# A change to a kernel

A Trainium2 kernel in Tile for eight cores. Each change is traced through the code before it is run; then its result is given, and at the end why.

## The inputs

From the reference program:

~~~python
kernel_name = 'mk_adaln_d1_jaxref_r8_b2aa2c'
~~~

The reference program's inputs, by name, type and shape, before any split over the cores:

~~~text
L0_attn_x: bfloat16 [32, 256, 128]
L0_attn_W_qkv: bfloat16 [3072, 128]
L0_attn_b_qkv: bfloat16 [3072]
L0_attn_W_o: bfloat16 [128, 1024]
L0_attn_b_o: bfloat16 [128]
L0_ffn_gate_weight: bfloat16 [32, 128]
L0_ffn_gate_bias: bfloat16 [32]
L0_ffn_w_gate: bfloat16 [32, 128, 64]
L0_ffn_w_up: bfloat16 [32, 128, 64]
L0_ffn_w_down: bfloat16 [32, 64, 128]
L0_ffn_shared_w_gate: bfloat16 [128, 64]
L0_ffn_shared_w_up: bfloat16 [128, 64]
L0_ffn_shared_w_down: bfloat16 [64, 128]
L0_ffn_anchor_w_gate: bfloat16 [16, 128, 32]
L0_ffn_anchor_w_up: bfloat16 [16, 128, 32]
L0_ffn_anchor_w_down: bfloat16 [16, 32, 128]
L0_c: bfloat16 [32, 128]
L0_wmod: bfloat16 [128, 768]
~~~

## The kernel

This version passes the check below.

~~~python
from contextlib import ExitStack
from concourse import mybir
from concourse.kernels.custom_comms.mesh import tile_mesh_allgather_device
from concourse.kernels.custom_comms.operand import DstId, remote_transfer
from concourse.libnrt import PhysicalAddress
from concourse.replica_groups import get_dma_mask_from_physical, logical_to_physical_core_id
F32 = mybir.dt.float32
BF16 = mybir.dt.bfloat16
ACT = mybir.ActivationFunctionType
ALU = mybir.AluOpType
AX = mybir.AxisListType
NEG = -1.0e30
def input_shard_spec():
    ax = ("core_a", "core_b", "hbm")
    return {"L0_attn_x": (ax, None, None), "L0_c": (ax, None)}
def kernel(tc, ins, outs):
    nc = tc.nc
    x, out = ins["L0_attn_x"], outs[0]
    rg = [list(range(8))]
    V, A, G = nc.vector, nc.scalar, nc.gpsimd
    def mm(o, lhsT, rhs, start, stop):
        nc.tensor.matmul(o, lhsT=lhsT, rhs=rhs, start=start, stop=stop, skip_group_check=True)
    es = ExitStack()
    with es:
        cp = es.enter_context(tc.sbuf_pool(name="const", bufs=1))
        wk = es.enter_context(tc.sbuf_pool(name="work", bufs=2))
        pt = es.enter_context(tc.sbuf_pool(name="pt", bufs=4))
        def ct(shape, dt, name):
            return cp.tile(shape, dt, name=name)
        X = ct([128, 8, 128], BF16, "X")
        xv = x.rearrange("b (p k) d -> p b (k d)", k=2)
        Xv = X[:].rearrange("p (b k) d -> p b (k d)", k=2)
        c4 = ct([4, 128], BF16, "c4")
        nc.scalar.dma_start(out=c4[:], in_=ins["L0_c"][:, :])
        A.preload_act_table_set("natural_log_exp_and_others")
        nc.sync.dma_start(out=Xv[:, 0], in_=xv[:, 0])
        wmod = ct([128, 768], BF16, "wmod")
        nc.sync.dma_start(out=wmod[:], in_=ins["L0_wmod"][:, :])
        Wn = ct([128, 8, 384], BF16, "Wn")
        wsrc = ins["L0_attn_W_qkv"].rearrange("(j p c) D -> p j (c D)", p=128, c=3)
        nc.scalar.dma_start(out=Wn[:, 0:4], in_=wsrc[:, 0:4])
        nc.sync.dma_start(out=Xv[:, 1], in_=xv[:, 1])
        b8 = ct([8, 384], BF16, "b8")
        nc.sync.dma_start(out=b8[:], in_=ins["L0_attn_b_qkv"].rearrange("(j e) -> j e", j=8))
        nc.sync.dma_start(out=Wn[:, 4:8], in_=wsrc[:, 4:8])
        cwB = ct([128, 20, 1024], BF16, "cwB")
        brow = cwB[0:1, 0:3].rearrange("o a b -> o (a b)")
        nc.sync.dma_start(out=brow, in_=ins["L0_attn_b_qkv"].rearrange("(o e) -> o e", o=1))
        nc.sync.dma_start(out=Xv[:, 2:4], in_=xv[:, 2:4])
        Won = ct([128, 1024], BF16, "Won")
        nc.sync.dma_start(out=Won[:], in_=ins["L0_attn_W_o"][:, :])
        borow = ct([1, 128], BF16, "borow")
        nc.sync.dma_start(out=borow[:], in_=ins["L0_attn_b_o"].rearrange("(o e) -> o e", o=1))
        gwn = ct([32, 128], BF16, "gwn")
        nc.sync.dma_start(out=gwn[:], in_=ins["L0_ffn_gate_weight"][:, :])
        gb16 = ct([128, 32], BF16, "gb16")
        nc.sync.dma_start(
            out=gb16[:],
            in_=ins["L0_ffn_gate_bias"].rearrange("(o e) -> o e", o=1).to_broadcast([128, 32]),
        )
        ones = ct([128, 128], BF16, "ones")
        V.memset(ones[:], 1.0)
        ident = ct([128, 128], BF16, "ident")
        G.memset(ident[:], 1.0)
        G.affine_select(
            out=ident[:], in_=ident[:], pattern=[[1, 128]], compare_op=ALU.is_equal,
            fill=0.0, base=0, channel_multiplier=-1,
        )
        eps1 = ct([128, 1], F32, "eps1")
        V.memset(eps1[:], 1e-5)
        eps2 = ct([128, 1], F32, "eps2")
        V.memset(eps2[:], 1.1920929e-07)
        mhalf = ct([128, 4], F32, "mhalf")
        V.memset(mhalf[:], -0.5)
        one = ct([128, 1], F32, "one")
        V.memset(one[:], 1.0)
        mean = ct([128, 128], BF16, "mean")
        V.memset(mean[:], 1.0 / 128)
        maskM = ct([128, 4, 128], BF16, "maskM")
        G.memset(maskM[:], 0.0)
        G.affine_select(
            out=maskM[:], in_=maskM[:], pattern=[[0, 4], [1, 128]], compare_op=ALU.is_ge,
            fill=NEG, base=0, channel_multiplier=-1,
        )
        WqT = ct([128, 8, 128], BF16, "WqT")
        WkT = ct([128, 8, 128], BF16, "WkT")
        WvT = ct([128, 8, 128], BF16, "WvT")
        wvf = WvT[:].rearrange("p a b -> p (a b)")
        WoTb = ct([128, 4, 8, 128], BF16, "WoTb")
        bcol = ct([128, 8], BF16, "bcol")
        bv = ct([128, 1024], BF16, "bv")
        G.memset(bv[:], 0.0)
        sel = ct([128, 128], BF16, "sel")
        V.memset(sel[:], 0.0)
        V.memset(sel[0:1, :], 1.0)
        mod = ct([128, 6, 4], F32, "mod")
        gaB = ct([128, 4, 128], BF16, "gaB")
        bob = ct([1, 4, 128], BF16, "bob")
        dgb = ct([128, 4, 128], BF16, "dgb")
        gwT = ct([128, 32], BF16, "gwT")
        nT = ct([128, 1024], BF16, "nT")
        qes = ExitStack()
        qkp = qes.enter_context(tc.sbuf_pool(name="qkp", bufs=1))
        qT = qkp.tile([128, 8, 1024], BF16, name="qT")
        kT = qkp.tile([128, 8, 1024], BF16, name="kT")
        X1 = ct([128, 8, 128], F32, "X1")
        h2T = ct([128, 1024], BF16, "h2T")
        cwT = ct([48, 1024], BF16, "cwT")
        outS = ct([128, 8, 128], BF16, "outS")
        cwd = nc.dram_tensor("cwd", [48, 1024], BF16)
        wg = ct([128, 42 * 64], BF16, "wg")
        wu = ct([128, 42 * 64], BF16, "wu")
        wd = ct([128, 21, 128], BF16, "wd")
        mps = es.enter_context(tc.psum_pool(name="mps", bufs=2))
        mcur = [mps]
        es2 = ExitStack()
        vps = es2.enter_context(tc.psum_pool(name="vps", bufs=1))
        def mtile(shape, dt, name="m"):
            return mcur[0].tile(shape, dt, name=name, tag="m")
        def rsqrt_act(o, i, scale, eps):
            A.activation(o, i, ACT.Ln, bias=eps, scale=scale)
            A.activation(o, o, ACT.Exp, scale=-0.5)
        scT = ct([128, 2, 4], BF16, "scT")
        def warm(n):
            ps = vps.tile([128, 4, 128], F32, name="vp")
            for _ in range(n):
                mm(ps[:], ones[:], ones[:].unsqueeze(1).to_broadcast([128, 4, 128]), True, True)
        def mod_a():
            cps = mtile([128, 4], BF16)
            nc.tensor.transpose(cps[:], c4[:], ident[0:4, 0:4])
            sg = wk.tile([128, 4], F32, name="sg")
            A.activation(sg[:], cps[:], ACT.Exp, scale=-1.0)
            V.tensor_scalar(sg[:], sg[:], 1.0, None, ALU.add)
            V.reciprocal(sg[:], sg[:])
            scf = wk.tile([128, 4], F32, name="scf")
            V.tensor_tensor(scf[:], sg[:], cps[:], ALU.mult)
            V.tensor_copy(scT[:, 0], scf[:])
            V.tensor_tensor(scT[:, 1], scf[:], scT[:, 0], ALU.subtract)
        def mod_b():
            mp = mtile([128, 6, 4], F32)
            for j in range(6):
                for v in range(2):
                    mm(mp[:, j], wmod[:, j * 128:(j + 1) * 128], scT[:, v], j == 0 and v == 0, v == 1)
            V.tensor_copy(mod[:], mp[:])
            cv = mod[:].rearrange("p (a c) b -> p a c b", a=2)[:, :, 1]
            V.tensor_scalar(cv, cv, 1.0, None, ALU.add)
        woT = ct([128, 8, 128], BF16, "woT")
        def wo_gate(b):
            G.tensor_tensor(bob[:, b], borow[:], gaB[0:1, b], ALU.mult)
            V.tensor_tensor(WoTb[:, b], woT[:],
                            gaB[:, b].unsqueeze(1).to_broadcast([128, 8, 128]), ALU.mult)
        def gates():
            yield ("V", .6, "")
            gv = mod[:].rearrange("p (a c) b -> p a c b", a=2)[:, :, 2]
            gc = ct([128, 2, 4], F32, "gc")
            sgn = ct([128, 2, 4], F32, "sgn")
            V.tensor_scalar(sgn[:], gv, 0.0, 2.0, ALU.is_ge, ALU.mult)
            V.tensor_scalar(sgn[:], sgn[:], -1.0, None, ALU.add)
            V.tensor_tensor(gc[:], gv, sgn[:], ALU.mult)
            V.scalar_tensor_tensor(gc[:], gc[:], 0.25, sgn[:], ALU.max, ALU.mult)
            yield ("G", 3.0, "")
            dga = ct([128, 4, 128], BF16, "dga")
            for b in range(4):
                G.tensor_scalar(dga[:, b], ident[:], gc[:, 0, b:b + 1], 1.0, ALU.mult, ALU.mult)
            for b in range(4):
                G.tensor_scalar(dgb[:, b], ident[:], gc[:, 1, b:b + 1], 1.0, ALU.mult, ALU.mult)
            yield ("P", .27, "a")
            gp = mtile([128, 4, 128], F32)
            mm(gp[:], ones[:], dga[:], True, True)
            yield ("A", .48, "f")
            A.copy(gaB[:], gp[:])
            yield ("P", .55, "a")
            tp = mtile([128, 8, 128], BF16)
            for j in range(8):
                nc.tensor.transpose(tp[:, j], Won[:, j * 128:(j + 1) * 128], ident[:])
            yield ("A", .9, "f")
            A.copy(woT[:], tp[:])
            yield ("P", .05, "a")
            tp = mtile([128, 32], BF16)
            nc.tensor.transpose(tp[:], gwn[:], ident[0:32, 0:32])
            yield ("V", .1, "f")
            V.tensor_copy(gwT[:], tp[:])
            for b in range(4):
                yield ("V", .62, "")
                wo_gate(b)
        def ln1(b):
            late = b >= 2
            E = G if late else V
            yield ("V", .6, "")
            st = wk.tile([128, 2, 6], F32, name="st")
            mv = wk.tile([128, 2, 2], F32, name="mv")
            for k in range(2):
                V.bn_stats(st[:, k], X[:, 2 * b + k])
            for k in range(2):
                V.bn_aggr(mv[:, k], st[:, k])
            rs = wk.tile([128, 2], F32, name="rs")
            xh = wk.tile([128, 2, 128], BF16, name="xh")
            yield ("G" if late else "V", 2.6 if late else 1.1, "")
            if late:
                G.tensor_scalar(rs[:], mv[:, :, 1], 1e-5, 1.0, ALU.add, ALU.mult)
                G.tensor_tensor(rs[:], rs[:], mhalf[:, 0:2], ALU.pow)
            else:
                rsqrt_act(rs[:], mv[:, :, 1], 1.0, eps1[:])
            for k in range(2):
                E.tensor_scalar(xh[:, k], X[:, 2 * b + k], mv[:, k, 0:1], rs[:, k:k + 1],
                                ALU.subtract, ALU.mult)
            yield ("P", .14, "a")
            tp = mtile([128, 2, 128], BF16)
            for k in range(2):
                nc.tensor.transpose(tp[:, k], xh[:, k], ident[:])
            hT = wk.tile([128, 256], BF16, name="hT")
            hq = wk.tile([128, 256], BF16, name="hq")
            yield ("V", .32, "f")
            V.tensor_scalar(hT[:], tp[:].rearrange("p k t -> p (k t)"), mod[:, 1, b:b + 1], mod[:, 0, b:b + 1],
                            ALU.mult, ALU.add)
            yield ("G", .65, "") if late else ("V", .2, "")
            E.tensor_tensor(hq[:], hT[:], hT[:], ALU.mult)
            yield ("P", .14, "a")
            sq = mtile([128, 256], F32)
            mm(sq[:], mean[:], hq[:], True, True)
            rr = wk.tile([128, 256], F32, name="rr")
            yield ("A", .8, "f")
            rsqrt_act(rr[:], sq[:], 1.0, eps2[:])
            yield ("G", .65, "") if late else ("V", .34, "")
            E.tensor_tensor(
                nT[:, b * 256:b * 256 + 256].rearrange("f (p k) -> f k p", k=2),
                hT[:].rearrange("f (k p) -> f k p", k=2), rr[:].rearrange("f (k p) -> f k p", k=2), ALU.mult)
        def w_prep(c, W, g, eng):
            tp = mtile([128, 4, 128], BF16)
            for j in range(4):
                nc.tensor.transpose(tp[:, j], Wn[:, 4 * g + j, c * 128:(c + 1) * 128], ident[:])
            dst = W[:, 4 * g:4 * g + 4]
            if eng is A:
                A.copy(dst, tp[:])
            else:
                eng.tensor_copy(dst, tp[:])
        def bias_prep():
            tp = mtile([128, 8], BF16)
            nc.tensor.transpose(tp[:], b8[:].rearrange("j (p c) -> j c p", c=3)[:, 1], ident[0:8, 0:8])
            V.tensor_copy(bcol[:], tp[:])
        def wv_prep(g):
            yield ("P", .27, "a")
            tp = mtile([128, 4, 128], BF16)
            for j in range(4):
                nc.tensor.transpose(tp[:, j], Wn[:, 4 * g + j, 256:384], ident[:])
            yield ("V", .33, "f")
            wv = wvf.rearrange("p (g par j d) -> p g par j d", g=2, par=2, j=4)
            tv = tp[:].rearrange("p j (par d) -> p par j d", par=2)
            V.tensor_copy(wv[:, g], tv)
            bsrc = brow.rearrange("o (g j par d c) -> o g c par j d", g=2, j=4, par=2, c=3)
            bdst = bv[0:1, :].rearrange("o (g par j d) -> o g par j d", g=2, par=2, j=4)
            G.tensor_copy(bdst[:, g], bsrc[:, g, 2])
        def qk_mm(b, jj, c):
            W = (WqT, WkT)[c]
            ps = mtile([128, 2, 256], F32)
            for i in range(2):
                mm(ps[:, i], W[:, 2 * jj + i], nT[:, b * 256:b * 256 + 256], True, True)
            return ps
        def qk_ev(b, jj, c, ps):
            d = (qT, kT)[c][:, 2 * jj:2 * jj + 2, b * 256:b * 256 + 256]
            if c == 0:
                A.copy(d, ps[:])
            else:
                V.tensor_tensor(d, ps[:], bcol[:, 2 * jj:2 * jj + 2].unsqueeze(2).to_broadcast([128, 2, 256]),
                                ALU.add)
        def qk(b, jj, c):
            qk_ev(b, jj, c, qk_mm(b, jj, c))
        units = [(b, g, par) for b in range(4) for g in range(2) for par in range(2)]
        st_ = {}
        def scores(u, x):
            smm(u, x)
            smax(u, x)
        def smax(u, x):
            d = st_[u]
            n = d["n", x] = pt.tile([128, 4 if x == 2 else 2], F32, name="n%d" % x)
            V.tensor_reduce(n[:], d["s", x][:], AX.X, ALU.max, negate=True)
        def smm(u, x):
            b, g, par = units[u]
            P = slice(par * 64, par * 64 + 64)
            t0 = b * 256
            d = st_.setdefault(u, {})
            if x < 2:
                sp = d["s", x] = spp.tile([128, 2, 256], F32, name="sp", tag="sp")
                mm(sp[:, :, 0:128], ident[:], maskM[:, 0:2], True, False)
                for j in range(2):
                    i = 4 * g + 2 * x + j
                    mm(sp[:, j], kT[P, i, t0:t0 + 128], qT[P, i, t0:t0 + 256], False, True)
            else:
                sp = d["s", x] = spp.tile([128, 4, 128], F32, name="sp", tag="sp")
                mm(sp[:], ident[:], maskM[:], True, False)
                for i in range(4):
                    mm(sp[:, i], kT[P, 4 * g + i, t0 + 128:t0 + 256], qT[P, 4 * g + i, t0 + 128:t0 + 256],
                       False, True)
        def exps(u, x):
            d = st_[u]
            if x == 0:
                d["sm"] = pt.tile([128, 8], F32, name="sm")
                d["P0"] = pt.tile([128, 4, 256], BF16, name="P0")
            sm, n, sp = d["sm"], d["n", x], d["s", x]
            if x < 2:
                for j in range(2):
                    i = 2 * x + j
                    A.activation(d["P0"][:, i], sp[:, j], ACT.Exp, bias=n[:, j:j + 1], accum_out=sm[:, i:i + 1])
            else:
                P1 = d["P1"] = pt.tile([128, 4, 128], BF16, name="P1")
                for i in range(4):
                    A.activation(P1[:, i], sp[:, i], ACT.Exp, bias=n[:, i:i + 1], accum_out=sm[:, 4 + i:5 + i])
        def values(u):
            b, g, par = units[u]
            vp = vps.tile([128, 2, 256], F32, name="vp")
            vc = (2 * g + par) * 256
            t0 = b * 256
            for _ in range(1):
                mm(vp[:], ones[:], ones[:].unsqueeze(1).to_broadcast([128, 4, 128]), True, True)
            mm(vp[:], sel[:], bv[:, vc:vc + 256].unsqueeze(1).to_broadcast([128, 2, 256]), True, False)
            for k in range(2):
                mm(vp[:, k], nT[:, t0 + k * 128:t0 + k * 128 + 128], wvf[:, vc:vc + 256], False, True)
            st_.setdefault(u, {})["vp"] = vp
        def vscale(u):
            d = st_[u]
            r = pt.tile([128, 8], F32, name="r")
            V.reciprocal(r[:], d["sm"][:])
            Vs = pt.tile([128, 8, 64], BF16, name="Vs")
            V.tensor_tensor(Vs[:], d["vp"][:].rearrange("p k (i d) -> p (k i) d", d=64),
                            r[:].unsqueeze(2).to_broadcast([128, 8, 64]), ALU.mult)
            d["Vs"] = Vs
        zts = {}
        def zmm(u, ih):
            b, g, _ = units[u]
            if b not in zts:
                zts[b] = wk.tile([128, 8, 256], BF16, name="zT")
            zp = mtile([128, 2, 256], F32)
            for par, uu in ((0, u - 1), (1, u)):
                P = slice(par * 64, par * 64 + 64)
                d = st_[uu]
                for j in range(2):
                    i = 2 * ih + j
                    mm(zp[P, j], d["Vs"][:, i], d["P0"][:, i], j == 0, False)
                    mm(zp[P, j, 128:256], d["Vs"][:, 4 + i], d["P1"][:, i], False, True)
            return zp
        def zev(u, ih, zp, eng):
            b, g, _ = units[u]
            j0 = 4 * g + 2 * ih
            if eng is A:
                A.copy(zts[b][:, j0:j0 + 2], zp[:])
            else:
                V.tensor_copy(zts[b][:, j0:j0 + 2], zp[:])
        def outproj(b):
            yield ("P", .95, "a")
            zT = zts[b]
            yp = mtile([128, 2, 128], F32)
            for k in range(2):
                if k:
                    yield ("P", .95, "")
                mm(yp[:, k], ident[:], X[:, 2 * b + k], k == 0, False)
                mm(yp[:, k], ones[0:1, :], bob[:, b], False, False)
                for j in range(8):
                    mm(yp[:, k], zT[:, j].rearrange("f (p k) -> f k p", k=2)[:, k], WoTb[:, b, j], False, j == 7)
            sc.at("opmm%d" % b, sc.t["P"] + .2)
            yield ("A", .27, "f")
            A.copy(X1[:, 2 * b:2 * b + 2], yp[:])
            yield ("V", .65, "")
            src = X1[:, 2 * b:2 * b + 2]
            st = wk.tile([128, 2, 6], F32, name="st2")
            mv = wk.tile([128, 2, 2], F32, name="mv2")
            for k in range(2):
                V.bn_stats(st[:, k], src[:, k])
                V.bn_aggr(mv[:, k], st[:, k])
            rs = wk.tile([128, 2], F32, name="rs2")
            yield ("G", .9, "")
            G.tensor_scalar(rs[:], mv[:, :, 1], 1e-5, 1.0, ALU.add, ALU.mult)
            G.tensor_tensor(rs[:], rs[:], mhalf[:, 0:2], ALU.pow)
            yield ("V", .5, "")
            xh = wk.tile([128, 2, 128], BF16, name="xh2")
            for k in range(2):
                V.tensor_scalar(xh[:, k], src[:, k], mv[:, k, 0:1], rs[:, k:k + 1],
                                ALU.subtract, ALU.mult)
            yield ("P", .14, "a")
            tp = mtile([128, 2, 128], BF16)
            for k in range(2):
                nc.tensor.transpose(tp[:, k], xh[:, k], ident[:])
            yield ("V", .45, "f")
            V.tensor_scalar(h2T[:, b * 256:b * 256 + 256].rearrange("f (p k) -> f k p", k=2), tp[:],
                            mod[:, 4, b:b + 1], mod[:, 3, b:b + 1], ALU.mult, ALU.add)
            if b % 2:
                sc.at("h2T%d" % (b // 2), sc.t["V"] + .2)
                yield from router(b // 2)
        def router(hb):
            t0 = hb * 512
            yield ("P", .1, "a")
            lp = mtile([128, 4, 32], F32)
            for k in range(4):
                mm(lp[:, k], h2T[:, t0 + k * 128:t0 + (k + 1) * 128], gwT[:], k == 0, True)
            s = wk.tile([128, 4, 32], F32, name="s")
            yield ("A", .55 if hb == 0 else .16, "f")
            if hb == 0:
                A.activation(s[:], lp[:], ACT.Exp, scale=-1.0)
                A.activation(s[:], s[:], ACT.Ln, bias=one[:])
                A.activation(s[:], s[:], ACT.Exp, scale=-1.0)
                yield ("V", .9, "")
            else:
                A.activation(s[:], lp[:], ACT.Tanh, scale=0.5)
                yield ("V", 1.0, "")
                V.tensor_scalar(s[:], s[:], 0.5, 0.5, ALU.mult, ALU.add)
            scb = wk.tile([128, 4, 4, 8], F32, name="scb")
            scf = scb[:].rearrange("p k a b -> p k (a b)")
            V.tensor_tensor(scf, s[:], gb16[:].unsqueeze(1).to_broadcast([128, 4, 32]), ALU.add)
            m8 = wk.tile([128, 4, 4, 8], F32, name="m8")
            for k in range(4):
                for a in range(4):
                    V.max(m8[:, k, a], scb[:, k, a])
                if k == 1:
                    yield ("V", .95, "")
            gs = wk.tile([128, 4, 8], F32, name="gs")
            G.memset(gs[:], NEG)
            V.tensor_tensor(gs[:, :, 0:4], m8[:, :, :, 0], m8[:, :, :, 1], ALU.add)
            gm = wk.tile([128, 4, 8], F32, name="gm")
            yield ("V", 1.15, "")
            for k in range(4):
                V.max(gm[:, k], gs[:, k])
            pen = wk.tile([128, 4, 4], F32, name="pen")
            V.tensor_tensor(pen[:], gs[:, :, 0:4], gm[:, :, 1:2].to_broadcast([128, 4, 4]), ALU.is_ge)
            V.tensor_scalar(pen[:], pen[:], -1.0, 1.0e30, ALU.add, ALU.mult)
            msk = wk.tile([128, 4, 4, 8], F32, name="msk")
            mskf = msk[:].rearrange("p k a b -> p k (a b)")
            V.tensor_tensor(
                msk[:].rearrange("p k a b -> p (k a) b"), scb[:].rearrange("p k a b -> p (k a) b"),
                pen[:].rearrange("p k a -> p (k a)").unsqueeze(2).to_broadcast([128, 16, 8]), ALU.add)
            yield ("V", .45, "")
            t8 = wk.tile([128, 4, 8], F32, name="t8")
            for k in range(4):
                V.max(t8[:, k], mskf[:, k])
            yield ("V", .9, "")
            w = wk.tile([128, 4, 32], F32, name="w")
            V.tensor_tensor(w[:], mskf, t8[:, :, 5:6].to_broadcast([128, 4, 32]), ALU.is_ge)
            V.tensor_tensor(w[:], w[:], s[:], ALU.mult)
            ws = wk.tile([128, 4], F32, name="ws")
            V.tensor_reduce(ws[:], w[:], AX.X, ALU.add)
            yield ("V", .9, "")
            V.tensor_scalar(ws[:], ws[:], 1e-20, 5.0, ALU.add, ALU.mult)
            V.reciprocal(ws[:], ws[:])
            cw = wk.tile([128, 4, 48], BF16, name="cw")
            V.tensor_tensor(cw[:, :, 0:32], w[:], ws[:].unsqueeze(2).to_broadcast([128, 4, 32]), ALU.mult)
            yield ("V", .85, "")
            oh = wk.tile([128, 4, 16, 2], F32, name="oh")
            V.tensor_tensor(oh[:].rearrange("p k a b -> p k (a b)"), mskf,
                            t8[:, :, 0:1].to_broadcast([128, 4, 32]), ALU.is_ge)
            oh2 = wk.tile([128, 4, 16], F32, name="oh2")
            V.tensor_tensor(oh2[:], oh[:, :, :, 0], oh[:, :, :, 1], ALU.max)
            V.tensor_scalar(cw[:, :, 32:48], oh2[:], 0.1, None, ALU.mult)
            yield ("P", .27, "a")
            tp = mtile([48, 4, 128], BF16)
            for k in range(4):
                nc.tensor.transpose(tp[:, k], cw[:, k], ident[:])
            hs = slice(t0, t0 + 512)
            yield ("V", .35, "f")
            V.tensor_copy(cwT[:, hs], tp[:].rearrange("p k t -> p (k t)"))
            nc.sync.dma_start(out=cwd[:, hs], in_=cwT[:, hs])
            ev = cwd[0:32, hs].rearrange("(m e) t -> e m t", e=2)
            for m0 in range(0, 16, 4):
                for e in range(2):
                    nc.sync.dma_start(out=cwB[e * 64:(e + 1) * 64, m0:m0 + 4, hs],
                                      in_=ev[e, m0:m0 + 4].unsqueeze(0).to_broadcast([64, 4, 512]))
            for m in range(20):
                sc.at("cw%d_%d" % (hb, m), sc.t["V"] + 4.5 + .4 * m)
            av = cwd[32:48, hs].rearrange("(m e) t -> e m t", e=4)
            for e in range(4):
                nc.sync.dma_start(out=cwB[e * 32:(e + 1) * 32, 16:20, hs],
                                  in_=av[e].unsqueeze(0).to_broadcast([32, 4, 512]))
        def moe_weights():
            V.tensor_copy(wg[0:1, 0:1], nT[0:1, 0:1])
            V.tensor_copy(wu[0:1, 0:1], nT[0:1, 0:1])
            V.tensor_copy(wd[0:1, 0:16, 0:1], nT[0:1, 0:16].unsqueeze(2))
            for t, n in ((wg, "gate"), (wu, "up")):
                nc.sync.dma_start(out=t[:, 0:2048].rearrange("h (e i) -> h e i", i=64),
                                  in_=ins["L0_ffn_w_" + n].rearrange("e h i -> h e i"))
                nc.sync.dma_start(out=t[:, 2048:2560].rearrange("h (e i) -> h e i", i=32),
                                  in_=ins["L0_ffn_anchor_w_" + n].rearrange("e h i -> h e i"))
                nc.sync.dma_start(out=t[:, 2560:2624], in_=ins["L0_ffn_shared_w_" + n][:, :])
            nc.sync.dma_start(out=wd[:, 0:16],
                              in_=ins["L0_ffn_w_down"].rearrange("(m e) i h -> (e i) m h", e=2))
            nc.sync.dma_start(out=wd[:, 16:20],
                              in_=ins["L0_ffn_anchor_w_down"].rearrange("(m e) i h -> (e i) m h", e=4))
            nc.sync.dma_start(out=wd[0:64, 20], in_=ins["L0_ffn_shared_w_down"][:, :])
        class Sched:
            def __init__(self):
                self.t = {"P": 0.0, "A": 0.0, "V": 0.0, "G": 0.0}
                self.ev = {}
                self.ops = []
                self.rel = []
                self.held = {}
            def at(self, name, t):
                self.ev[name] = t
            def op(self, name, opts, deps=(), dl=0.0, m=""):
                self.ops.append([name, opts, list(deps), dl, m, None])
            def chain(self, name, gen, deps=(), dl=0.0, rest=None):
                self.step(name, gen, deps, dl, "", rest=rest)
            def step(self, name, gen, deps, dl, hold, last=0.0, rest=None):
                try:
                    eng, us, m = next(gen)[:3]
                except StopIteration:
                    self.ev[name] = last
                    return
                self.ops.append([name, [(eng, us, None)], list(deps), dl, m, (gen, hold, rest)])
            def run(self, until=None):
                while self.ops and not (until and all(u in self.ev for u in until)):
                    can = []
                    for o in self.ops:
                        name, opts, deps, dl, m, ch = o
                        if any(d not in self.ev for d in deps):
                            continue
                        r = max([self.ev[d] for d in deps], default=0.0)
                        if "a" in m:
                            if len(self.rel) >= 2:
                                if self.rel[-2] is None:
                                    continue
                                r = max(r, self.rel[-2])
                        _, k = min((max(self.t[p[0]], r) + (p[3] if len(p) > 3 else 0.0), k) for k, p in enumerate(opts))
                        can.append((max(self.t[opts[k][0]], r), dl - (12.0 if "f" in m else 0.0), o, k))
                    assert can, [o[0] for o in self.ops]
                    first = min(c[0] for c in can)
                    st, _, o, k = min((c for c in can if c[0] <= first + 0.3), key=lambda c: c[1])
                    name, opts, deps, dl, m, ch = o
                    eng, us, fn = opts[k][:3]
                    self.ops.remove(o)
                    self.t[eng] = st + us
                    done = st + us + 0.2
                    hold = None
                    if "a" in m:
                        self.rel.append(None)
                        hold = len(self.rel) - 1
                        self.held[name] = hold
                    if "f" in m:
                        key = name if name in self.held else name + ("mm",)
                        self.rel[self.held.pop(key)] = done
                    if ch:
                        self.ev[(name, "seg")] = done
                        self.step(name, ch[0], [(name, "seg")], dl + 0.3 if ch[2] is None else ch[2], hold, done)
                    else:
                        fn()
                        self.ev[name] = done
        sc = Sched()
        ET = mybir.EngineType
        man = es.enter_context(tc.manual_schedule(engines={ET.PE, ET.Activation, ET.DVE}))
        with tc.psum_pool(name="pro", bufs=5) as pro:
            mcur[0] = pro
            def go(gen, n):
                for _ in range(n):
                    next(gen, None)
            l0, l1 = ln1(0), ln1(1)
            warm(4)
            go(l0, 2)
            mod_a()
            go(l0, 1)
            warm(2)
            mod_b()
            go(l0, 1)
            w_prep(0, WqT, 0, A)
            go(l0, 2)
            w_prep(1, WkT, 0, V)
            go(l0, 1)
            bias_prep()
            go(l1, 2)
            go(l0, 1)
            warm(1)
            w_prep(0, WqT, 1, A)
            go(l0, 1)
            warm(2)
            mcur[0] = mps
        spp = es2.enter_context(tc.psum_pool(name="spp", bufs=5, reuse_waits="tile"))
        qk(0, 0, 0)
        qk(0, 0, 1)
        warm(1)
        qk(0, 1, 0)
        smm(0, 0)
        smax(0, 0)
        w_prep(1, WkT, 1, A)
        qk(0, 1, 1)
        warm(2)
        scores(0, 1)
        scores(0, 2)
        moe_weights()
        def l1rest():
            yield ("V", 1.1, "")
            next(l1)
            yield ("P", .14, "a")
            next(l1)
            yield ("V", .32, "f")
            next(l1)
            yield ("V", .2, "")
            next(l1)
            yield ("P", .14, "a")
            next(l1)
            yield ("A", .8, "f")
            next(l1)
            yield ("V", .34, "")
            next(l1, None)
        sc.t.update({"P": 1.6, "A": 0.0, "V": 2.8, "G": 0.0})
        for x in range(3):
            sc.at(("AS", x), 0.0)
            sc.at(("AM", x), (0.0, 1.5, 2.1)[x])
        for k in range(2):
            sc.at(("Q", 0, k, 0), 0.0)
            sc.at(("Q", 0, k, 1), 0.0)
        sc.at("ln0", 0.0)
        def T(u):
            return 4.4 * u
        sc.chain("ln1", l1rest(), dl=T(4) - 9)
        for g in range(2):
            sc.chain("wv%d" % g, wv_prep(g), deps=[("X", 3 * g)] if g else [], dl=T(2 * g) + 1.2)
        sc.chain("ln2", ln1(2), deps=[("X", 5)], dl=T(8) - 10)
        sc.chain("gates", gates(), deps=[("X", 7)], dl=T(6))
        sc.chain("ln3", ln1(3), deps=[("X", 16)], dl=T(12) - 10)
        def unit(u):
            b, g, par = units[u]
            n = u // 2
            box = {}
            if par == 0 and n > 0:
                for i in range(2):
                    for c in range(2):
                        def f(i=i, c=c):
                            box[i, c] = qk_mm(b, 2 * g + i, c)
                        def e(i=i, c=c):
                            qk_ev(b, 2 * g + i, c, box[i, c])
                        sc.op(("Q", n, i, c, "mm"), [("P", .3, f)],
                              ["ln%d" % b] + ([("X", 3 * (2 * n - 5 + i) + 1)] if 2 * n - 5 + i >= 0 else []),
                              dl=T(2 * n) - 7 + .45 * i, m="a")
                        sc.op(("Q", n, i, c), [(("A", .48, e) if c == 0 else ("V", .6, e))],
                              [("Q", n, i, c, "mm")], dl=T(2 * n) - 6.4 + .45 * i, m="f")
            z4 = [("Z", n - 2, ih, "mm") for ih in range(2)] if u >= 4 else []
            for x in range(3):
                k = 3 * u + x
                if u > 0:
                    qd = [("Q", n, i, c) for i in ((0,), (1,), (0, 1))[x] for c in range(2)]
                    sc.op(("AS", k), [("P", (.5, .5, .75)[x], lambda x=x: smm(u, x))],
                          qd + [("AS", k - 1)] + ([("X", k - 5)] if k > 4 else []), dl=T(u) - 1.6 + .9 * x)
                    sc.op(("AM", k), [("V", .6, lambda x=x: smax(u, x))], [("AS", k)], dl=T(u) - .8 + .9 * x)
                sc.op(("X", k), [("A", (.9, .9, 1.38)[x], lambda x=x: exps(u, x))],
                      [("AM", k)] + ([("X", k - 1)] if k else []) + z4, dl=T(u) + .9 * x)
            sc.op(("VP", u), [("P", .82, lambda: values(u))],
                  ["ln%d" % b, "wv%d" % g] + ([("VS", u - 1)] if u else []), dl=T(u) + 3.0)
            sc.op(("VS", u), [("V", .85, lambda: vscale(u))], [("X", 3 * u + 2), ("VP", u)], dl=T(u) + 3.4)
            if par == 1:
                for ih in range(2):
                    def zf(ih=ih):
                        box["z", ih] = zmm(u, ih)
                    def ze(eng, ih=ih):
                        return lambda: zev(u, ih, box["z", ih], eng)
                    sc.op(("Z", n, ih, "mm"), [("P", .5, zf)], [("VS", u), ("VS", u - 1)]
                          + (["opmm%d" % (b - 2)] if b > 1 else []), dl=T(u) + 5.5, m="a")
                    sc.op(("Z", n, ih), [("A", .48, ze(A)), ("V", .6, ze(V))], [("Z", n, ih, "mm")], dl=T(u) + 6, m="f")
        for u in range(16):
            unit(u)
        for b in range(4):
            sc.chain("op%d" % b, outproj(b), dl=min(T(4 * b + 4) + 14, T(16) - 2), rest=T(11) if b < 2 else T(16) - 2,
                     deps=["gates"] + (["op%d" % (b - 1)] if b % 2 else []) + [("Z", 2 * b + g, ih) for g in range(2) for ih in range(2)])
        sc.run(until=[("VS", 15)])
        qes.close()
        es2.close()
        lp = es.enter_context(tc.sbuf_pool(name="late", bufs=1, reuse_waits="tile"))
        every = [lp.tile([128, 8, 512], BF16, name=f"every{c}") for c in range(2)]
        def send(c):
            mine = outS[:, 4 * c:4 * c + 4].rearrange("p a b -> p (a b)")
            tile_mesh_allgather_device(tc, every[c][:], mine, "R p f -> S p R f", replica_groups=rg)
            put(c, 0, nc.sync)
            put(c, 1, nc.sync)
        ov = out.rearrange("(r c b) (p k) d -> c b p r (k d)", r=8, c=2, k=2)
        def put(c, bb, eng):
            eng.dma_start(out=ov[c, bb], in_=every[c][:, :, bb * 256:bb * 256 + 256])
        def send_rank0(c):
            mine = outS[:, 4 * c:4 * c + 4].rearrange("p a b -> p (a b)")
            with tc.collective(replica_groups=rg, shared_outs=[every[c][:]], sems=2) as cc:
                for arm in tc.SwitchCoreId([mybir.EngineType.Pool, mybir.EngineType.SP], n=256):
                    rank = arm.logical % 8
                    to = logical_to_physical_core_id(arm.logical - rank, arm.node_id_4, trn_type="TRN2")
                    mask = get_dma_mask_from_physical(arm.pa.phys, to)
                    pa = PhysicalAddress.from_phys(to)
                    for bb in range(2):
                        h = slice(bb * 256, bb * 256 + 256)
                        cc.remote_dma_fused([remote_transfer(
                            dst_ids=[DstId(rid=pa.rid, pnc=pa.pnc)], dma_engine_mask=mask,
                            remote_sem=cc.sems[bb].sem, src=mine[:, h], dst=every[c][:, rank, h])])
                    if rank == 0:
                        n = sum(bin(get_dma_mask_from_physical(
                            logical_to_physical_core_id(arm.logical + r, arm.node_id_4, trn_type="TRN2"),
                            to)).count("1") for r in range(8))
                        for bb in range(2):
                            h = slice(bb * 256, bb * 256 + 256)
                            cc.wait_inc(cc.sems[bb], n, acquire=[every[c][:, :, h]])
                            put(c, bb, nc.sync)
        lw = es.enter_context(tc.sbuf_pool(name="lw", bufs=6, reuse_waits="tile"))
        with tc.psum_pool(name="oup", bufs=1, reuse_waits="tile") as op_, tc.psum_pool(name="gup", bufs=2, reuse_waits="tile") as gp, tc.psum_pool(name="uup", bufs=3, reuse_waits="tile") as up:
            items = [(c, m) for c in range(2) for m in [20] + list(range(20))]
            acc = {}
            def item(i):
                c, m = items[i]
                hs = slice(c * 512, c * 512 + 512)
                n = 64 if m == 20 else 128
                d = {}
                def f_g():
                    d["g"] = gp.tile([128, 512], F32, name="g_")
                    if i < 4:
                        mm(d["g"][:], ones[:], ones[:].unsqueeze(1).to_broadcast([128, 4, 128]), True, True)
                    mm(d["g"][0:n], wg[:, m * 128:m * 128 + n], h2T[:, hs], True, True)
                def f_u():
                    d["u"] = up.tile([128, 512], F32, name="u_")
                    mm(d["u"][0:n], wu[:, m * 128:m * 128 + n], h2T[:, hs], True, True)
                def f_s():
                    d["s"] = lw.tile([128, 512], BF16, name="s_")
                    A.activation(d["s"][0:n], d["g"][0:n], ACT.Silu)
                def f_c():
                    d["us"] = lw.tile([128, 512], BF16, name="us")
                    A.copy(d["us"][0:n], d["u"][0:n])
                    sc.op(("M", i), [("V", .36, lambda: f_m("us"))], [("C", i), ("S", i)], dl=B + .9)
                def f_cv():
                    f_m("u")
                    sc.at(("M", i), sc.t["V"] + .1)
                def f_m(k):
                    d["a"] = lw.tile([128, 512], BF16, name="a_")
                    V.tensor_tensor(d["a"][0:n], d[k][0:n], d["s"][0:n], ALU.mult)
                def f_w(eng):
                    def f():
                        d["a2"] = lw.tile([128, 512], BF16, name="a2")
                        eng.tensor_tensor(d["a2"][:], d["a"][:], cwB[:, m, hs], ALU.mult)
                    return f
                def f_d():
                    if m == 20:
                        acc[c] = op_.tile([128, 512], F32, name="op")
                    mm(acc[c][:], wd[0:n, m], d["a" if m == 20 else "a2"][0:n], m == 20, m == 19)
                def dep(k, x):
                    return [(k, x)] if x >= 0 else []
                B = T(16) + 3 + .8 * i
                h2 = ["op%d" % (2 * c), "h2T%d" % c]
                sc.op(("G", i), [("P", .27, f_g)], h2 + dep("G", i - 1) + dep("S", i - 2), dl=B)
                sc.op(("U", i), [("P", .27, f_u)], h2 + dep("U", i - 1) + dep("C", i - 3), dl=B + .05)
                sc.op(("S", i), [("A", .5, f_s)], [("G", i)] + dep("D", i - 6) + dep("S", i - 1), dl=B + .3)
                sc.op(("C", i), [("A", .48, f_c, .5), ("V", .62, f_cv)], [("U", i), ("S", i)] + dep("C", i - 1),
                      dl=B + .5)
                if m < 20:
                    sc.op(("W", i), [("G", 1.12, f_w(G), 1.2 if i > 38 else 0.0), ("V", .38, f_w(V), .4)], [("M", i), "cw%d_%d" % (c, m)],
                          dl=B + 1.2)
                sc.op(("D", i), [("P", .27, f_d)], [("W", i) if m < 20 else ("M", i)] + dep("D", i - 1)
                      + (["FO0"] if c else []), dl=B + 2.2)
            def fo_(c):
                def f():
                    box["fo", c] = wk.tile([128, 512], BF16, name="fo")
                    A.copy(box["fo", c][:], acc[c][:])
                return f
            def fp_(c):
                def f():
                    fp = box["fp", c] = mtile([128, 4, 128], F32)
                    for t in range(4):
                        fv = box["fo", c][:, t // 2 * 256:t // 2 * 256 + 256].rearrange("f (p k) -> f k p", k=2)
                        mm(fp[:, t], fv[:, t % 2], dgb[:, 2 * c + t // 2], t == 0, True)
                return f
            def os_(c):
                def f():
                    V.tensor_tensor(outS[:, 4 * c:4 * c + 4], box["fp", c][:], X1[:, 4 * c:4 * c + 4], ALU.add)
                    (send, send_rank0)[c](c)
                return f
            box = {}
            for i in range(len(items)):
                item(i)
            for c in range(2):
                sc.op("FO%d" % c, [("A", .48, fo_(c))], [("D", 21 * c + 20)], dl=0.0)
                sc.op(("FP", c, "mm"), [("P", .3, fp_(c))], ["FO%d" % c], dl=0.0, m="a")
                sc.op(("FP", c), [("V", .6, os_(c))], [("FP", c, "mm")], dl=0.0, m="f")
            sc.run()
~~~

## The check

Each version is built for the chip and then run in the instruction-level simulator with its race detector on. The run must end, and the outputs must be finite and agree with the reference within bounds. A version can fail by a data race, a semaphore race, a deadlock, NaN or inf, wrong values, a read of memory that it has not written, or a refusal by the build. The simulator fills memory that was never written with NaN and refuses most reads of bytes that still belong to an earlier tile. Tile gives a tile its slot at its first write; tiles of one tag take their slots in the order in which the code first writes them, while other ready work may be reordered; a deadlock over slots is found when the kernel is built. The race detector takes semaphore waits and drains, with what follows from them, as order. Queue order serves between TensorE's matmuls and transposes, except in the row-tile case below; on another engine it does not order a compute instruction's write after an earlier compute instruction's read, whatever the distance. It also counts as data races, when nothing orders them, two engines on one PSUM bank and 32-partition quadrant, reads included; two matmuls from different row tiles of one tiling mode into one bank and quadrant; and two Pool instructions in which different Q7 cores both read or both write the same 16 partitions, the cores being counted from each operand's start partition. A wait on an engine's compute instruction covers its earlier compute instructions. Most reads of SBUF or PSUM bytes last written under another tensor's name are refused, padding included.

## Change 1, to the kernel above

~~~diff
--- before.py
+++ after.py
@@ -397,57 +397,66 @@
                 A.activation(s[:], lp[:], ACT.Exp, scale=-1.0)
                 A.activation(s[:], s[:], ACT.Ln, bias=one[:])
                 A.activation(s[:], s[:], ACT.Exp, scale=-1.0)
-                yield ("V", .9, "")
+                yield ("G", .3, "")
             else:
                 A.activation(s[:], lp[:], ACT.Tanh, scale=0.5)
-                yield ("V", 1.0, "")
+                yield ("V", .65, "")
                 V.tensor_scalar(s[:], s[:], 0.5, 0.5, ALU.mult, ALU.add)
+            E, e = (G, "G") if hb == 0 else (V, "V")
             scb = wk.tile([128, 4, 4, 8], F32, name="scb")
             scf = scb[:].rearrange("p k a b -> p k (a b)")
-            V.tensor_tensor(scf, s[:], gb16[:].unsqueeze(1).to_broadcast([128, 4, 32]), ALU.add)
+            E.tensor_tensor(scf, s[:], gb16[:].unsqueeze(1).to_broadcast([128, 4, 32]), ALU.add)
+            gs = wk.tile([128, 4, 8], F32, name="gs")
+            G.memset(gs[:], NEG)
             m8 = wk.tile([128, 4, 4, 8], F32, name="m8")
             for k in range(4):
+                if k % 2 == 0:
+                    yield ("V", .65, "")
                 for a in range(4):
                     V.max(m8[:, k, a], scb[:, k, a])
-                if k == 1:
-                    yield ("V", .95, "")
-            gs = wk.tile([128, 4, 8], F32, name="gs")
-            G.memset(gs[:], NEG)
-            V.tensor_tensor(gs[:, :, 0:4], m8[:, :, :, 0], m8[:, :, :, 1], ALU.add)
+            yield (e, .25, "")
+            E.tensor_tensor(gs[:, :, 0:4], m8[:, :, :, 0], m8[:, :, :, 1], ALU.add)
             gm = wk.tile([128, 4, 8], F32, name="gm")
-            yield ("V", 1.15, "")
+            yield ("V", .35, "")
             for k in range(4):
                 V.max(gm[:, k], gs[:, k])
+            yield (e, .8, "")
             pen = wk.tile([128, 4, 4], F32, name="pen")
-            V.tensor_tensor(pen[:], gs[:, :, 0:4], gm[:, :, 1:2].to_broadcast([128, 4, 4]), ALU.is_ge)
-            V.tensor_scalar(pen[:], pen[:], -1.0, 1.0e30, ALU.add, ALU.mult)
+            E.tensor_tensor(pen[:], gs[:, :, 0:4], gm[:, :, 1:2].to_broadcast([128, 4, 4]), ALU.is_ge)
+            E.tensor_scalar(pen[:], pen[:], -1.0, 1.0e30, ALU.add, ALU.mult)
             msk = wk.tile([128, 4, 4, 8], F32, name="msk")
             mskf = msk[:].rearrange("p k a b -> p k (a b)")
-            V.tensor_tensor(
+            E.tensor_tensor(
                 msk[:].rearrange("p k a b -> p (k a) b"), scb[:].rearrange("p k a b -> p (k a) b"),
                 pen[:].rearrange("p k a -> p (k a)").unsqueeze(2).to_broadcast([128, 16, 8]), ALU.add)
             yield ("V", .45, "")
             t8 = wk.tile([128, 4, 8], F32, name="t8")
             for k in range(4):
                 V.max(t8[:, k], mskf[:, k])
-            yield ("V", .9, "")
+            yield (e, .6, "")
             w = wk.tile([128, 4, 32], F32, name="w")
-            V.tensor_tensor(w[:], mskf, t8[:, :, 5:6].to_broadcast([128, 4, 32]), ALU.is_ge)
-            V.tensor_tensor(w[:], w[:], s[:], ALU.mult)
+            E.tensor_tensor(w[:], mskf, t8[:, :, 5:6].to_broadcast([128, 4, 32]), ALU.is_ge)
+            E.tensor_tensor(w[:], w[:], s[:], ALU.mult)
+            oh = wk.tile([128, 4, 16, 2], F32, name="oh")
+            oh2 = wk.tile([128, 4, 16], F32, name="oh2")
+            cw = wk.tile([128, 4, 48], BF16, name="cw")
+            def anchors():
+                E.tensor_tensor(oh[:].rearrange("p k a b -> p k (a b)"), mskf,
+                                t8[:, :, 0:1].to_broadcast([128, 4, 32]), ALU.is_ge)
+                E.tensor_tensor(oh2[:], oh[:, :, :, 0], oh[:, :, :, 1], ALU.max)
+                E.tensor_scalar(cw[:, :, 32:48], oh2[:], 0.1, 1.0, ALU.mult, ALU.mult)
+            if hb == 0:
+                anchors()
+            yield ("V", .75, "")
             ws = wk.tile([128, 4], F32, name="ws")
             V.tensor_reduce(ws[:], w[:], AX.X, ALU.add)
-            yield ("V", .9, "")
             V.tensor_scalar(ws[:], ws[:], 1e-20, 5.0, ALU.add, ALU.mult)
             V.reciprocal(ws[:], ws[:])
-            cw = wk.tile([128, 4, 48], BF16, name="cw")
-            V.tensor_tensor(cw[:, :, 0:32], w[:], ws[:].unsqueeze(2).to_broadcast([128, 4, 32]), ALU.mult)
-            yield ("V", .85, "")
-            oh = wk.tile([128, 4, 16, 2], F32, name="oh")
-            V.tensor_tensor(oh[:].rearrange("p k a b -> p k (a b)"), mskf,
-                            t8[:, :, 0:1].to_broadcast([128, 4, 32]), ALU.is_ge)
-            oh2 = wk.tile([128, 4, 16], F32, name="oh2")
-            V.tensor_tensor(oh2[:], oh[:, :, :, 0], oh[:, :, :, 1], ALU.max)
-            V.tensor_scalar(cw[:, :, 32:48], oh2[:], 0.1, None, ALU.mult)
+            yield (e, .3, "")
+            E.tensor_tensor(cw[:, :, 0:32], w[:], ws[:].unsqueeze(2).to_broadcast([128, 4, 32]), ALU.mult)
+            if hb == 1:
+                yield ("V", .85, "")
+                anchors()
             yield ("P", .27, "a")
             tp = mtile([48, 4, 128], BF16)
             for k in range(4):
~~~

### Trace

1. The diff in order, all inside `router(hb)`:
   - The segment after the three activations for `hb == 0` becomes `yield ("G", .3, "")`. For `hb == 1` the V cost falls to .65.
   - `E, e = (G, "G") if hb == 0 else (V, "V")` picks the engine for the add into `scb`.
   - The `gs` tile and `G.memset(gs[:], NEG)` move ahead of the sixteen `V.max` calls. Those now have yields at k = 0 and k = 2.
   - The sum into `gs[:, :, 0:4]`, `pen`, `msk` and `w` move to E, with yields between them.
   - `oh`, `oh2` and `cw` are declared earlier. `anchors()` writes `cw[:, :, 32:48]`, before the weights for hb 0 and after them for hb 1. The scale is now `0.1, 1.0, ALU.mult, ALU.mult`.
   - `ws` is formed in one V segment, then E writes `cw[:, :, 0:32]`.
   - No tag, shape, PSUM tile, DMA or semaphore is renamed.

2. Can the Python bookkeeping break on the new yields? `Sched.t` holds `"G": 0.0`, and `step` takes `next(gen)[:3]`, so `("G", .3, "")` is a valid segment. `ln1` already yields "G" for late blocks. The `"a"`/`"f"` pairs are `("P", .1, "a")` with `("A", ..., "f")`, and `("P", .27, "a")` with `("V", .35, "f")`. The diff puts nothing between either pair, so `held[name]` is filled and popped exactly as before. The two-bank rotation of `mps` keeps one hold per `mtile`. `E` is assigned once per generator, so the closure `anchors` sees this generator's engine even when two chains interleave. This holds.

3. Is every Pool operand in reach? For hb 0 the Pool operands are `s`, `gb16`, `scb`, `m8`, `gs`, `gm`, `pen`, `msk`, `t8`, `w`, `oh`, `oh2`, `ws` and `cw`. All come from `wk` or `cp`, which are SBUF pools. The PSUM tile `lp` is read only by `A.activation(s[:], lp[:], ...)`, and the closing `tp` is read by V. The Trainium skill's page "PSUM — Partial Sum Buffer" bars GpSimd from PSUM, and no moved line touches it.

4. Are the operand forms legal on Pool?
   - The add into `scb` takes fp32 `s` and bf16 `gb16` broadcast to [128, 4, 32]. A bf16 and fp32 pair on Pool already occurs in late `ln1`, with `hT` and `rr` into `nT`.
   - The `gs` sum reads `m8[:, :, :, 0]`: [128, 4, 4] with steps 32 and 8, two free dims.
   - The `msk` add is [128, 16, 8] with `pen` at step 0.
   - `oh[:, :, :, 0]` is [128, 4, 16] at step 2.
   - Every operand starts at partition 0 and fits in three dims.
   - The operations are add, mult, max and `is_ge`. Pool in this code runs `pow`, `mult`, and a compare inside `affine_select`. An elementwise `is_ge` through `tensor_tensor` on Pool is new. The GPSIMD page describes that instruction as an ordinary software loop in fp32; the Trainium skill does not list compare operations one by one. A small doubt about the build remains.

5. Is each byte written before its first read, hb 0? G writes all of `scb`, then V.max fills `m8[:, k, a]` for k = 0..3, a = 0..3, all 16 groups of 8. The memset fills `gs` columns 0..7 and the sum overwrites 0..3. `V.max(gm[:, k], gs[:, k])` then reads eight values, four of them NEG. `gm[:, :, 1:2]` is the second largest. `pen`, `msk`, `t8` and `w` follow in dependency order. `cw` gets columns 32..47 from `anchors` and 0..31 from the weights, so the transpose of `cw[:, k]` sees all 48. For hb 1 the order of those two writes is swapped and the union is the same.

6. Does the engine handoff leave an unordered pair? The chain crosses A→G (`s`), G→V (`scb`), V→G (`m8`), G→V (`gs`), V→G (`gm`), G→V (`msk`), V→G (`t8`), G→V (`w`), V→G (`ws`) and G→PE (`cw`). All are Tile tiles without a critical section, so each RAW and WAW pair is tracked and given a wait. Pool to Pool pairs, such as memset then sum on `gs` or `pen` twice in place, need a wait only where another core wrote the partitions read. Every operand starts at partition 0, so core k serves 16k..16k+15 of all of them. No two cores share a slice.

7. Can slots or the manual order lock up? PE, Activation and DVE run in traced order and Pool is free. The tags `scb`, `m8`, `gs`, `gm`, `pen`, `msk`, `t8`, `w`, `ws`, `cw`, `oh` and `oh2` are written twice in all, by hb 0 and hb 1, and `wk` has bufs=2. Each instance has its own slot and no write waits for a release. `scf` in `router` is a view of `scb`, not the tile of `mod_a`. Every V instruction depends only on Pool work traced before it, and Pool's work depends only on earlier V or A lines, so the traced order itself is a valid execution.

8. Could the altered timing starve shared tags? `st2`, `mv2`, `rs2` and `xh2` have two slots, used in turn by op0..op3. op1 waits for op0 and op3 waits for op2. op3's first write reuses op1's slot, whose last reader sits before op1's router. op3 also needs `("Z", 7, ih)` from unit 15, while op1 has `rest=T(11)` = 48.4 and becomes ready after unit 7. Its segments therefore come out long before op3. The changed costs are fractions of a microsecond.

9. Do values move? Adds and compares are fp32 on both engines. `pen` is 0 or -1e30, as before. `oh2` is 0 or 1, and 0.1·1.0 rounds to the same bf16. The threshold `t8[:, :, 5:6]` comes from the same `mskf` that it is compared with, so `is_ge` selects the same six experts. `cwd` and `cwB` read the finished `cwT` as before.

10. Weighing: the memory, ordering and slot questions close on printed lines. The riskiest new access is Pool's `is_ge` against `t8`, ordered by Tile's wait on `V.max(t8[:, k], mskf[:, k])`. The only remaining doubt is whether the build takes that compare on Pool. The forecast is a pass, with refusal by the build as the distant alternative.

Verdict before the run: it passes the check (chance of passing: 88 in 100).

### Result

The version was refused by the build.

~~~text
AssertionError: tensor_tensor on nc.gpsimd: is_ge with in0 dt.float32, in1 dt.float32 and out dt.float32 has no Pool-engine datapath: with a floating-point out the Pool engine runs only pow, or add, subtract and mult on floating-point inputs (neuron-cc: NCC_IBIR766 "the Pool engine only supports pow/add/subtract/mult for float TensorTensor", or NCC_IXCG966 / NCC_IXCG083 when in0 is a 32- or 64-bit integer); use nc.vector.tensor_tensor
~~~

## Trying a fix

The build refuses `tensor_tensor` on `nc.gpsimd` with `is_ge` and three dt.float32 operands: for a float output Pool runs only pow, add, subtract and mult. Step 4 left this open as a small doubt. For `hb == 0` the change sets `E` to `G`, so the compare into `pen` is the first such line traced. The compares into `w` and `oh` repeat the slip, and `ALU.max` into `oh2` is outside the allowed list too, though step 4 counts it as usable. A repair can give these four instructions to the Vector engine. The adds into `scb`, `gs` and `msk`, the products into `w` and `cw`, and the `tensor_scalar` lines of add and mult can stay on Pool, which keeps the offload.

~~~diff
--- before.py
+++ after.py
@@ -418,10 +418,10 @@
             E.tensor_tensor(gs[:, :, 0:4], m8[:, :, :, 0], m8[:, :, :, 1], ALU.add)
             gm = wk.tile([128, 4, 8], F32, name="gm")
-            yield ("V", .35, "")
+            yield ("V", .45, "")
             for k in range(4):
                 V.max(gm[:, k], gs[:, k])
-            yield (e, .8, "")
             pen = wk.tile([128, 4, 4], F32, name="pen")
-            E.tensor_tensor(pen[:], gs[:, :, 0:4], gm[:, :, 1:2].to_broadcast([128, 4, 4]), ALU.is_ge)
+            V.tensor_tensor(pen[:], gs[:, :, 0:4], gm[:, :, 1:2].to_broadcast([128, 4, 4]), ALU.is_ge)
+            yield (e, .6, "")
             E.tensor_scalar(pen[:], pen[:], -1.0, 1.0e30, ALU.add, ALU.mult)
             msk = wk.tile([128, 4, 4, 8], F32, name="msk")
@@ -434,18 +434,18 @@
             for k in range(4):
                 V.max(t8[:, k], mskf[:, k])
-            yield (e, .6, "")
             w = wk.tile([128, 4, 32], F32, name="w")
-            E.tensor_tensor(w[:], mskf, t8[:, :, 5:6].to_broadcast([128, 4, 32]), ALU.is_ge)
-            E.tensor_tensor(w[:], w[:], s[:], ALU.mult)
+            V.tensor_tensor(w[:], mskf, t8[:, :, 5:6].to_broadcast([128, 4, 32]), ALU.is_ge)
             oh = wk.tile([128, 4, 16, 2], F32, name="oh")
             oh2 = wk.tile([128, 4, 16], F32, name="oh2")
             cw = wk.tile([128, 4, 48], BF16, name="cw")
             def anchors():
-                E.tensor_tensor(oh[:].rearrange("p k a b -> p k (a b)"), mskf,
+                V.tensor_tensor(oh[:].rearrange("p k a b -> p k (a b)"), mskf,
                                 t8[:, :, 0:1].to_broadcast([128, 4, 32]), ALU.is_ge)
-                E.tensor_tensor(oh2[:], oh[:, :, :, 0], oh[:, :, :, 1], ALU.max)
+                V.tensor_tensor(oh2[:], oh[:, :, :, 0], oh[:, :, :, 1], ALU.max)
                 E.tensor_scalar(cw[:, :, 32:48], oh2[:], 0.1, 1.0, ALU.mult, ALU.mult)
             if hb == 0:
                 anchors()
+            yield (e, .4, "")
+            E.tensor_tensor(w[:], w[:], s[:], ALU.mult)
             yield ("V", .75, "")
             ws = wk.tile([128, 4], F32, name="ws")
~~~

No `is_ge` or `max` is left in a Pool `tensor_tensor`; in `router` Pool keeps only add and mult there. The new handoffs on `pen`, `w`, `oh` and `oh2` are accesses to whole tiles that Tile orders, with two slots for two blocks. The shifted yields only reorder independent segments, and the traced order stays executable. What remains is a second build rule on a Pool `tensor_scalar` or mixed dtypes, which `ln1` and `gates` already exercise, or a fault that depends on the new order. Chance of passing: 88 in 100.

The patched version passed the check.

The run confirms that the build takes the add and mult lines left on Pool and that the new order passes the check; the patched version was not run on a chip. The patch cures the fault. It gives up three compares and the maximum on Pool for `hb == 0`. No try tested its two hunks or the four moved instructions singly. The forecast's sentence on new handoffs is false for `oh`: its write and its reads all stand on V, and `oh2` reads the halves `oh[:, :, :, 0]` and `oh[:, :, :, 1]`.

## Why change 1 failed

The deciding rule is the build's list of float `tensor_tensor` operations on Pool, and it comes from the refusal itself. What protected these lines before the change is that all four stood on `nc.vector` for both values of `hb`: `V.tensor_tensor(pen[:], ...)` and its counterparts for `w`, `oh` and `oh2`.

On a chip. The build refuses this version, so no program exists and nothing reaches a chip.

The trace in hindsight. Step 4 went wrong. It saw that "An elementwise `is_ge` through `tensor_tensor` on Pool is new" and kept only "A small doubt", after reasoning from a page that walks through a `TENSOR_TENSOR` add. That a loop can add says nothing about whether the build takes a compare.

The precedents it named do not cover the case: the compare inside `affine_select` is another instruction, and `pow` and `mult` are other operations. Its list also left out `ALU.add` and `ALU.subtract`, which late `ln1` runs on Pool through `tensor_scalar`. It included max among the operations of the moved lines without asking about it, although no Pool line of the passing kernel uses it. Every `tensor_tensor` and `tensor_scalar` call printed there on Pool uses add, subtract, mult or pow, and every `is_ge` through either stands on V. That pattern was visible before the run.

Step 9 leaned on the same assumption: "Adds and compares are fp32 on both engines." Step 10 named the right doubt but weighed it as distant. Steps 3 and 5 hold on the printed lines. Step 7 says that Pool's work "depends only on earlier V or A lines". That leaves out the DMA into `gb16` and Pool's own earlier writes, such as those of `scb` and `pen`; all of these are traced earlier too, so its conclusion stands. Step 6 reaches a sound conclusion because Tile tracks the pairs, but its sentence that Pool to Pool pairs need a wait only where another core wrote the partitions read is too narrow: by the check, queue order on Pool does not order a write after an earlier read.

To carry over. When a change moves elementwise work to Pool, check each `tensor_tensor` operation and dtype against what the build accepts there: with a floating-point output, the message allows only pow, or add, subtract and mult on floating-point inputs. A compare inside `affine_select` is no precedent.
